# A change to a kernel

A Trainium2 kernel in raw Bass. Each change is traced through the code before it is run; then its result is given, and at the end why.

## The inputs

From the reference program:

~~~python
kernel_name = 'mk_adaln_ffn_d2_seqx_r4_25f96d'
~~~

The reference program's inputs, by name, type and shape:

~~~text
x: float32 [64, 64, 512]
itok_B_1_198: int32 [64]
itok_B_0_6: int32 [64]
L0_cond_weights: float32 [200, 64, 64]
L0_ffn_gate_w: float32 [1408, 512]
L0_ffn_up_w: float32 [1408, 512]
L0_ffn_down_w: float32 [512, 1408]
L0_ffn_gate_s: float32 [1408]
L0_ffn_up_s: float32 [1408]
L0_ffn_down_s: float32 [512]
L1_cond_W: float32 [512, 512]
L1_cond_A: float32 [8, 16, 512]
L1_cond_Bm: float32 [8, 512, 16]
L1_cond_scalings: float32 [8]
L1_ffn_weight: float32 [512, 512]
L1_ffn_bias: float32 [512]
~~~

## The kernel

This version passes the check below. Parts that the changes do not touch are left out, as marked.

~~~python
from contextlib import ExitStack
import concourse.bass as bass
from concourse import mybir
ALU = mybir.AluOpType
ACT = mybir.ActivationFunctionType
AX = mybir.AxisListType
F32 = mybir.dt.float32
F32R = mybir.dt.float32r
BF16 = mybir.dt.bfloat16
I32 = mybir.dt.int32
RMAX = bass.bass_isa.ReduceOp.max
RADD = bass.bass_isa.ReduceOp.add
P = 128
LOW_BITS = 0xFFF
ROUND = 12582912.0
EPS = 1e-5
def adaln_ffn_kernel(nc, x_rows, x_cols, mix_idx, adapter_idx, mix_w, ffn0_w, gate_s, up_s, down_s,
                     w_t, a_t, b_t, scalings, qw_t, bias, out):
    BATCHES, C, D = x_rows.shape
    N_MIX = mix_w.shape[0]
    TILES = ffn0_w.shape[1]
    KD = D // P
    TOK = 512
    NB = TOK // C
    PAIRS = NB // 2
    CHUNKS = BATCHES // NB
    RANK = P // scalings.shape[0]
    H_AT, FFN_AT = 2, 7
    SCALE_AFTER, Q_AFTER = 3, (3, 4)
    GROUPS = ((0,), (1,), (2,), (3, 4), (5, 6), (7, 8), (9, 10))
    TEST_AFTER = {0: (2,), 1: (3, 4), 2: (5,), 3: (6,), 4: (7,), 5: (8,), 6: (9,), 7: (10,)}
    HALF = TOK // 2
    MIX_BANKS = (2, 3, 0, 1)
    H_BANKS = (1, 2, 3, 1)
    FFN_BANKS = (2, 3, 0, 1)
    with ExitStack() as ctx:
        def sb(name, shape, dt):
            return ctx.enter_context(nc.sbuf_tensor(name, shape, dt))
        def sem(name):
            return ctx.enter_context(nc.semaphore(name))
# ... lines 41 to 51 left out
        xr = sb("xr", [P, PAIRS, D], F32)
        mixw = sb("mixw", [P, PAIRS, P], F32)
        y_hi = sb("y_hi", [P, KD, TOK], F32R)
        y_lo = sb("y_lo", [P, KD, TOK], F32R)
# ... lines 56 to 59 left out
        xc = sb("xc", [P, KD, TOK], F32)
# ... lines 61 to 76 left out
        ds = sb("ds", [P, KD], F32)
        bs = sb("bs", [P, KD], F32)
        mix_i = sb("mix_i", [1, BATCHES], I32)
        ad_i = sb("ad_i", [P, BATCHES], I32)
        ad_f = sb("ad_f", [P, BATCHES], F32)
        scal = sb("scal", [P, P // RANK], F32)
        part_i = sb("part_i", [P, 2], I32)
        nums_i = sb("nums_i", [P, P // RANK], I32)
        own_i = sb("own_i", [P, 1], F32)
        nums = sb("nums", [P, P // RANK], F32)
        own = sb("own", [P, P // RANK], F32)
        own_s = sb("own_s", [P, 1], F32)
        mask = sb("mask", [P, BATCHES], F32)
# ... lines 90 to 92 left out
        tile_stage = [h[:, 0:3, :], xc[:, 0:3, :], w_stage[:, 0:3, :]]
        STAGES = len(tile_stage)
        raw = nc.dram_tensor("raw", (P, TILES, 3, D), F32).ap()
        silu_warm = sb("silu_warm", [P, 1], F32)
        wsum = sb("wsum", [P, 4], F32)
        bank = [ctx.enter_context(nc.psum_tensor(f"bank{n}", [P, TOK], F32)) for n in range(4)]
        acc = [ctx.enter_context(nc.psum_tensor(f"acc{m}", [P, TOK], F32)) for m in range(KD)]
        small_in = sem("small_in")
        mix_idx_in = sem("mix_idx_in")
        ab_in = sem("ab_in")
        w_in = sem("w_in")
# ... lines 104 to 110 left out
        stored = [sem(f"stored{m}") for m in range(KD)]
        mix_done = sem("mix_done")
        gate_done = sem("gate_done")
# ... lines 114 to 117 left out
        h_done = sem("h_done")
        ffn_done = sem("ffn_done")
        y_hi_done = sem("y_hi_done")
# ... lines 121 to 124 left out
        h_out = sem("h_out")
        tile_kept = sem("tile_kept")
        silu_ready = sem("silu_ready")
        w_hi_done = sem("w_hi_done")
        mixw_zero = sem("mixw_zero")
        mask_step = sem("mask_step")
# ... lines 131 to 133 left out
        y_lo_done = sem("y_lo_done")
# ... lines 135 to 144 left out
        deq_done = sem("deq_done")
        out_done = sem("out_done")
# ... lines 147 to 150 left out
        warm_zero = sem("warm_zero")
        iota_done = sem("iota_done")
# ... lines 153 to 160 left out
        mix_idx_dram = mix_idx.rearrange("(a b) -> a b", a=1)
        def tok(c):
            return bass.ds(c * TOK, TOK)
        def toks_of(half):
            return slice(half * HALF, (half + 1) * HALF)
        def last_bank(half, m):
            return (acc, bank)[half][m][:, 0:HALF]
        def load_mix_weight(eng, c, j):
            w = eng.value_load(mix_i[0:1, bass.ds(c * NB + j, 1)], min_val=0, max_val=N_MIX - 1)
            half = slice(C * (j % 2), C * (j % 2) + C)
            eng.dma_start(mixw[half, j // 2, half],
                          mix_w[bass.ds(w, 1)].rearrange("a c d -> (a c) d")).then_inc(mixw_in[j // 2], 16)
        block = ctx.enter_context(nc.Block())
        @block.sync
        def _(sp):
            def load_rows(c):
                sp.dma_start(xr[:], xr_dram[bass.ds(c, 1)].rearrange("a p q t -> (a p) q t")).then_inc(xr_in, 16)
            def load_mix(c):
                load_rows(c)
                for j in range(NB):
                    load_mix_weight(sp, c, j)
            def load_cols(c, m):
                sp.dma_start(xc[:, m, :], x_cols[m * P:(m + 1) * P, tok(c)]).then_inc(xc_in[m], 16)
            def store(c):
                for m in range(KD):
                    sp.wait_ge(out_done, KD * c + m + 1)
                    sp.dma_start(out[m * P:(m + 1) * P, tok(c)], xc[:, m, :]).then_inc(stored[m], 16)
            def load_tile(i):
                if i >= STAGES:
                    sp.wait_ge(tested, i - STAGES + 1)
                sp.dma_start(tile_stage[i % STAGES], ffn0_w[:, i]
                             ).then_inc(tile_in[i], 16)
            def load_raw(group):
                sp.wait_ge(flag_done, group[-1] + 1)
                low_bits = sp.value_load(flags[0:1, group[-1]:group[-1] + 1].bitcast(I32))
                with sp.If(low_bits != 0):
                    for i in group:
                        sp.dma_start(raw[:, i], ffn0_w[:, i]).then_inc(raw_copied[i], 16)
                    for i in group:
                        sp.wait_ge(raw_copied[i], 16)
                        sp.dma_start(ffn0[:, i].bitcast(F32), raw[:, i]).then_inc(raw_in[i], 16)
                with sp.Else():
                    sp.nop()
            sp.dma_start(mix_i[:], mix_idx_dram).then_inc(mix_idx_in, 16)
            load_rows(0)
            load_tile(0)
            sp.wait_ge(mix_idx_in, 16)
            sp.wait_ge(mixw_zero, 1)
            for j in range(NB // 2):
# ... lines 210 to 228 left out
            load_raw(GROUPS[-1])
            def steady(c, last):
                if not last:
                    sp.wait_ge(mix_done, (c + 1) * KD)
                    load_mix(c + 1)
                store(c - 1)
                for m in range(KD):
                    sp.wait_ge(stored[m], c * 16)
                    load_cols(c, m)
            with sp.Fori(1, CHUNKS - 1) as c:
                steady(c, False)
            steady(CHUNKS - 1, True)
            c = CHUNKS - 1
            for half in range(2):
                for m in range(KD):
                    sp.wait_ge(out_done, (c + half) * KD + m + 1)
                    sp.dma_start(out[m * P:(m + 1) * P, bass.ds(c * TOK + half * HALF, HALF)],
                                 xc[:, m, toks_of(half)]).then_inc(stored[m], 16)
            for m in range(KD):
                sp.wait_ge(stored[m], (CHUNKS + 1) * 16)
        @block.tensor
        def _(pe):
            def mix_product(t, pair):
                return pe.matmul(bank[MIX_BANKS[t]][:, pair * P:(pair + 1) * P], xr[:, pair, t * P:(t + 1) * P],
                                 mixw[:, pair, :], start=True, stop=True)
            def first_mix():
                pe.wait_ge(xr_in, 16)
                for pair in range(PAIRS):
                    pe.wait_ge(mixw_in[pair], 2 * 16)
                    for t in range(KD):
                        mm = mix_product(t, pair)
                        if pair == PAIRS - 1:
                            mm.then_inc(mix_done, 1)
            def mix(c):
                pe.wait_ge(xr_in, (c + 1) * 16)
                for pair in range(PAIRS):
                    pe.wait_ge(mixw_in[pair], (c + 1) * 2 * 16)
                for t in range(KD):
                    if t == 0:
                        pe.wait_ge(hid_done, c * TILES - 1)
                    if t == 2:
                        pe.wait_ge(silu_done, c * TILES)
                    if t == 3:
                        pe.wait_ge(hid_done, c * TILES)
                    for pair in range(PAIRS):
                        mm = mix_product(t, pair)
                    mm.then_inc(mix_done, 1)
            def split_products(psum, lhs, hi, lo, exact, first, last):
                n = len(lhs)
                for k in range(n):
                    for part in (hi[k], lo[k]):
                        mm = pe.matmul(psum, lhs[k][exact], part if exact else part.bitcast(F32),
                                       start=first and k == 0 and part is hi[k],
                                       stop=last and k == n - 1 and part is lo[k])
                return mm
            def weight(i, which, k):
                w = ffn0[:, i, which, k * P:(k + 1) * P]
                return w.bitcast(F32), w
            ys_hi = [y_hi[:, k, :] for k in range(KD)]
            ys_lo = [y_lo[:, k, :] for k in range(KD)]
            def gate_up(i, exact):
                a, b = 2 * (i % 2), 2 * (i % 2) + 1
                split_products(bank[a][:], [weight(i, 0, k) for k in range(KD)], ys_hi, ys_lo, exact,
                               True, True).then_inc(gate_done, 1)
                return a, b
            def up(i, b, exact):
                split_products(bank[b][:], [weight(i, 1, k) for k in range(KD)], ys_hi, ys_lo, exact,
                               True, True).then_inc(up_done, 1)
            def down(c, i, exact):
                pe.wait_ge(hid_lo_done, c * TILES + i + 1)
                for m in range(KD):
                    mm = split_products(acc[m][:], [weight(i, 2, m)], [hid_hi[:, i % 2, :]], [hid_lo[:, i % 2, :]],
                                        exact, i == 0, i == TILES - 1)
                    if i == TILES - 1:
                        mm.then_inc(acc_done, 1)
                if i < TILES - 1:
                    mm.then_inc(down_tile, 1)
            def three(psum, whi, wlo, hi, lo, first, last):
                pe.matmul(psum, whi, hi, start=first, stop=False)
                pe.matmul(psum, whi, lo, start=False, stop=False)
                return pe.matmul(psum, wlo, hi, start=False, stop=last)
            def adapter_down(c, silu_now, last):
                pe.wait_ge(silu_done, silu_now)
                for n, k in enumerate((0, 2, 1, 3) if last else range(KD)):
                    if last and k % 2:
                        pe.wait_ge(x1_lo_odd, k // 2 + 1)
                    else:
                        pe.wait_ge(x1_lo_done, c * KD + n + 1)
                    mm = three(bank[0][:], a_hi[:, k, :], a_lo[:, k, :], x1_hi[:, k, :], x1_lo[:, k, :],
                               n == 0, n == KD - 1)
                mm.then_inc(xa_done, 1)
            def h_base(m, psum, toks):
                cols = slice(m * P, (m + 1) * P)
                for k in range(KD):
                    three(psum, w_hi[:, k, cols], w_lo[:, k, cols], x1_hi[:, k, toks], x1_lo[:, k, toks],
                          k == 0, False)
            def h_adapt(c, m, psum, toks):
                cols = slice(m * P, (m + 1) * P)
                if m == 0:
                    pe.wait_ge(xa_lo_done, c + 1)
                three(psum, b_hi[:, cols], b_lo[:, cols], xa_hi[:, toks], xa_lo[:, toks], False, True
                      ).then_inc(h_done, 1)
            def ffn_tile(m, psum, toks, q_before):
                for k in range(KD):
                    if m == 0 and k % 2 == 0:
                        pe.wait_ge(q_done, q_before + k // 2 + 1)
                    mm = pe.matmul(psum, qw[:, k, m * P:(m + 1) * P], q[:, k, toks],
                                   start=(k == 0), stop=(k == KD - 1))
                mm.then_inc(ffn_done, 1)
            every = slice(0, TOK)
            def h_tile(c, m):
                h_base(m, bank[H_BANKS[m]][:], every)
                h_adapt(c, m, bank[H_BANKS[m]][:], every)
            def chunk(c, last, exact):
                n = c * TILES
                for i in range(TILES):
                    if i == H_AT:
                        adapter_down(c - 1, n + 1, False)
                        pe.wait_ge(hid_done, n + 1)
                        h_tile(c - 1, 0)
                        pe.wait_ge(silu_done, n + 2)
                        h_tile(c - 1, 1)
                        pe.wait_ge(hid_done, n + 2)
                        h_tile(c - 1, 2)
                        pe.wait_ge(h_out, (c - 1) * KD + 1)
                        h_tile(c - 1, 3)
                    if i == FFN_AT:
                        pe.wait_ge(qw_done, 1)
                        pe.wait_ge(hid_done, n + 6)
                        ffn_tile(0, bank[FFN_BANKS[0]][:], every, 2 * (c - 1))
                        ffn_tile(1, bank[FFN_BANKS[1]][:], every, 2 * (c - 1))
                        pe.wait_ge(silu_done, n + 7)
                        ffn_tile(2, bank[FFN_BANKS[2]][:], every, 2 * (c - 1))
                        pe.wait_ge(hid_done, n + 7)
                        ffn_tile(3, bank[FFN_BANKS[3]][:], every, 2 * (c - 1))
                    if i == 0:
                        pe.wait_ge(y_lo_done, (c + 1) * KD)
                    elif i == H_AT:
                        pe.wait_ge(xa_masked, c)
                    elif i == H_AT + 1:
                        pe.wait_ge(h_out, (c - 1) * KD + 2)
                    elif i == FFN_AT:
                        pe.wait_ge(deq_done, (c - 1) * KD + 1)
                    elif i == FFN_AT + 1:
                        pe.wait_ge(deq_done, (c - 1) * KD + 3)
                    elif i > 1:
                        pe.wait_ge(silu_done, n + i - 1)
                    a, b = gate_up(i, exact)
                    if i == H_AT:
                        pe.wait_ge(h_out, (c - 1) * KD + 4)
                    elif i == H_AT + 1:
                        pe.wait_ge(h_out, (c - 1) * KD + 3)
                    elif i == FFN_AT:
                        pe.wait_ge(deq_done, (c - 1) * KD + 2)
                    elif i == FFN_AT + 1:
                        pe.wait_ge(deq_done, (c - 1) * KD + 4)
                    elif i > 1:
                        pe.wait_ge(hid_done, n + i - 1)
                    up(i, b, exact)
                    if i == 1:
                        pe.wait_ge(x1_done, c * KD)
                    if i == TILES - 1 and not last:
                        mix(c + 1)
                    if i >= 1:
                        down(c, i - 1, exact)
                down(c, TILES - 1, exact)
            first_mix()
            for group in GROUPS:
                i0, i1 = group[0], group[-1]
                pe.wait_ge(flag_done, i1 + 1)
                low_bits = pe.value_load(flags[0:1, i1:i1 + 1].bitcast(I32))
                def tiles(exact):
                    for i in group:
                        if i == 0:
                            pe.wait_ge(y_lo_done, KD)
                        if i > 1:
                            pe.wait_ge(hid_done, i - 1)
                        if not exact:
                            pe.wait_ge(raw_in[i], 16)
                        a, b = gate_up(i, exact)
                        up(i, b, exact)
                        if i == TILES - 1:
                            mix(1)
                        if i >= 1:
                            down(0, i - 1, exact)
                    if i1 == TILES - 1:
                        down(0, TILES - 1, exact)
# ... lines 416 to 428 left out
                chunk(CHUNKS - 1, True, False)
            c = CHUNKS - 1
            adapter_down(c, CHUNKS * TILES, True)
            for half in range(2):
                if half == 1:
                    pe.wait_ge(hid_done, CHUNKS * TILES)
                for m in range(KD):
                    h_base(m, last_bank(half, m), toks_of(half))
                for m in range(KD):
                    h_adapt(c, m, last_bank(half, m), toks_of(half))
            for half in range(2):
                pe.wait_ge(h_out, c * KD + (half + 1) * KD)
                for m in range(KD):
                    ffn_tile(m, last_bank(half, m), toks_of(half), 2 * (c + half))
        @block.scalar
        def _(act):
            act.wait_ge(mix_idx_in, 16)
            act.wait_ge(mixw_zero, 1)
            for j in range(NB // 2, NB):
                load_mix_weight(act, 0, j)
            def y_high(c):
                for t, b in enumerate(MIX_BANKS):
                    act.wait_ge(mix_done, c * KD + t + 1)
                    act.activation(y_hi[:, t, :], bank[b][:], ACT.Copy).then_inc(y_hi_done, 1)
            def silu(c, i, first):
                act.wait_ge(gate_done, c * TILES + i + 1)
                if not (first and i < 2):
                    act.wait_ge(hid_done, c * TILES + max(i - 1, 0))
                act.activation(gated[:, i % 2, :], bank[2 * (i % 2)][:], ACT.Silu,
                               scale=gs[:, i:i + 1]).then_inc(silu_done, 1)
            def hid_high(c, i, first):
                act.wait_ge(hid_done, c * TILES + i + 1)
                if i < 2 and not first:
                    act.wait_ge(acc_done, c * KD)
                elif i >= 2:
                    act.wait_ge(down_tile, c * (TILES - 1) + i - 1)
                act.activation(hid_hi[:, i % 2, :], hid[:, i % 2, :], ACT.Copy).then_inc(hid_hi_done, 1)
            def copy_h(n, m, psum, toks):
                act.wait_ge(h_done, n)
                act.activation(h[:, m, toks], psum, ACT.Copy).then_inc(h_out, 1)
            def keep_tile(i):
                act.wait_ge(tile_in[i], 16)
                act.activation(ffn0[:, i], tile_stage[i % STAGES], ACT.Copy).then_inc(tile_kept, 1)
            def x1_high(c):
                for m in range(KD):
                    act.wait_ge(x1_done, c * KD + m + 1)
                    act.activation(x1_hi[:, m, :], xc[:, m, :], ACT.Copy).then_inc(x1_hi_done, 1)
            def xa_high(c):
                act.wait_ge(xa_masked, c + 1)
                act.activation(xa_hi[:], xa[:], ACT.Copy).then_inc(xa_hi_done, 1)
            def chunk(c, last):
                for i in range(TILES):
                    if i == 0:
                        x1_high(c - 1)
                    if i == H_AT:
                        xa_high(c - 1)
                        for m in range(KD):
                            copy_h((c - 1) * KD + m + 1, m, bank[H_BANKS[m]][:], slice(0, TOK))
                    silu(c, i, False)
                    hid_high(c, i, False)
                if not last:
                    y_high(c + 1)
            act.wait_ge(warm_zero, 1)
            act.activation(silu_warm[:], silu_warm[:], ACT.Silu).then_inc(silu_ready, 1)
            keep_tile(0)
            y_high(0)
            keep_tile(1)
            act.wait_ge(small_in, 16 * 6)
            for i in range(TILES):
                silu(0, i, True)
                hid_high(0, i, True)
                for j in TEST_AFTER.get(i, ()):
                    keep_tile(j)
                if i == 4:
                    act.wait_ge(ab_in, 32)
                    act.activation(a_hi[:], a_stage[:], ACT.Copy).then_inc(w_hi_done, 1)
                if i == 5:
                    act.activation(b_hi[:], b_stage[:], ACT.Copy).then_inc(w_hi_done, 1)
                k = i - 7
                if 0 <= k < KD:
                    if k == 0:
                        act.wait_ge(w_in, 16)
                    act.activation(w_hi[:, k, :], w_stage[:, k, :], ACT.Copy).then_inc(w_hi_done, 1)
            y_high(1)
            with act.Fori(1, CHUNKS - 1) as c:
                chunk(c, False)
            chunk(CHUNKS - 1, True)
            x1_high(CHUNKS - 1)
            xa_high(CHUNKS - 1)
            for half in range(2):
                for m in range(KD):
                    copy_h((CHUNKS - 1 + half) * KD + m + 1, m, last_bank(half, m), toks_of(half))
        @block.vector
        def _(dve):
            def y_low(c):
                for t, b in enumerate(MIX_BANKS):
                    dve.wait_ge(y_hi_done, c * KD + t + 1)
                    dve.tensor_tensor(y_lo[:, t, :], bank[b][:], y_hi[:, t, :].bitcast(F32),
                                      ALU.subtract).then_inc(y_lo_done, 1)
            def hidden(c, i, first):
                dve.wait_ge(up_done, c * TILES + i + 1)
                dve.wait_ge(silu_done, c * TILES + i + 1)
                if not (first and i < 2):
                    dve.wait_ge(hid_lo_done, c * TILES + max(i - 1, 0))
                dve.scalar_tensor_tensor(out=hid[:, i % 2, :], in0=bank[2 * (i % 2) + 1][:], scalar=us[:, i:i + 1],
                                         in1=gated[:, i % 2, :], op0=ALU.mult, op1=ALU.mult
                                         ).then_inc(hid_done, 1)
            def x1(c):
                for m in range(KD):
                    dve.wait_ge(acc_done, c * KD + m + 1)
                    dve.wait_ge(xc_in[m], (c + 1) * 16)
                    dve.scalar_tensor_tensor(out=xc[:, m, :], in0=acc[m][:], scalar=ds[:, m:m + 1],
                                             in1=xc[:, m, :], op0=ALU.mult, op1=ALU.add).then_inc(x1_done, 1)
            def xa_mask(c):
                dve.wait_ge(xa_done, c + 1)
                of_batch = mask[:, bass.ds(c * NB, NB)].rearrange("p (b a) -> p b a", a=1).broadcast_to([P, NB, C])
                dve.tensor_tensor(xa[:].rearrange("p (b d) -> p b d", d=C),
                                  bank[0][:].rearrange("p (b d) -> p b d", d=C), of_batch,
                                  ALU.mult).then_inc(xa_masked, 1)
            every = slice(0, TOK)
            def h_max(n, toks):
                dve.wait_ge(h_out, (n + 1) * KD)
                dve.tensor_reduce(amax[:, toks], h[:, :, toks].rearrange("p m n -> p n m"), AX.X, ALU.max,
                                  apply_absolute_value=True).then_inc(amax_done, 1)
            def h_scale(n, toks):
                dve.wait_ge(amax_all_done, n + 1)
                dve.tensor_scalar(scale[:, toks], amax_all[:, toks], EPS, 1.0 / 127.0, ALU.max, ALU.mult
                                  ).then_inc(scale_done, 1)
                dve.wait_ge(scale_done, n + 1)
                dve.reciprocal(rscale[:, toks], scale[:, toks]).then_inc(rscale_done, 1)
            def quantise(n, pair, toks):
                ms = slice(2 * pair, 2 * pair + 2)
                step = 2 * n + pair + 1
                dve.wait_ge(rscale_done, n + 1)
                both = rscale[:, toks].rearrange("p (a n) -> p a n", a=1).broadcast_to([P, 2, toks.stop - toks.start])
                dve.tensor_tensor(h[:, ms, toks], h[:, ms, toks], both, ALU.mult).then_inc(q_scaled, 1)
                dve.wait_ge(q_scaled, step)
                dve.tensor_scalar(h[:, ms, toks], h[:, ms, toks], 127.0, -128.0, ALU.min, ALU.max
                                  ).then_inc(q_clipped, 1)
                dve.wait_ge(q_clipped, step)
                dve.tensor_scalar(q[:, ms, toks], h[:, ms, toks], ROUND, ROUND, ALU.add, ALU.subtract
                                  ).then_inc(q_done, 1)
            def result(n, m, psum, toks):
                dve.wait_ge(ffn_done, n * KD + m + 1)
                dve.scalar_tensor_tensor(out=deq[:, m % 2, toks], in0=psum, scalar=wsum[:, 2:3],
                                         in1=scale[:, toks], op0=ALU.mult, op1=ALU.mult).then_inc(deq_done, 1)
                dve.wait_ge(deq_done, n * KD + m + 1)
                dve.scalar_tensor_tensor(out=xc[:, m, toks], in0=deq[:, m % 2, toks], scalar=bs[:, m:m + 1],
                                         in1=xc[:, m, toks], op0=ALU.add, op1=ALU.add).then_inc(out_done, 1)
            def test_tile(i):
                low = tile_stage[i % STAGES].bitcast(I32)
                dve.wait_ge(tile_kept, i + 1)
                dve.tensor_scalar(low, low, LOW_BITS, None, ALU.bitwise_and).then_inc(low_done, 1)
                dve.wait_ge(low_done, i + 1)
                dve.tensor_reduce(inexact[:, i:i + 1], low, AX.XY, ALU.max).then_inc(inexact_done, 1)
                dve.wait_ge(inexact_done, i + 1)
                dve.tensor_reduce(inexact_to[:, i:i + 1], inexact[:, 0:i + 1], AX.X, ALU.max).then_inc(tested, 1)
            def chunk(c, last):
                x1(c - 1)
                for i in range(TILES):
                    if i == H_AT:
                        xa_mask(c - 1)
                        h_max(c - 1, every)
                    if i == FFN_AT:
                        for m in range(KD):
                            result(c - 1, m, bank[FFN_BANKS[m]][:], every)
                    hidden(c, i, False)
                    if i == SCALE_AFTER:
                        h_scale(c - 1, every)
                    for pair in range(2):
                        if i == Q_AFTER[pair]:
                            quantise(c - 1, pair, every)
                if not last:
                    y_low(c + 1)
            dve.memset(mixw[:], 0.0).then_inc(mixw_zero, 1)
            test_tile(0)
            y_low(0)
            test_tile(1)
            dve.wait_ge(iota_done, 2)
            dve.wait_ge(small_in, 16 * 6)
            dve.tensor_scalar(part_i[:, 1:2], part_i[:, 0:1], RANK.bit_length() - 1, None,
                              ALU.arith_shift_right).then_inc(mask_step, 1)
            dve.tensor_copy(nums[:], nums_i[:]).then_inc(mask_step, 1)
            dve.tensor_copy(ad_f[:], ad_i[:]).then_inc(mask_step, 1)
            dve.wait_ge(mask_step, 3)
            dve.tensor_copy(own_i[:], part_i[:, 1:2]).then_inc(mask_step, 1)
            dve.wait_ge(mask_step, 4)
            dve.scalar_tensor_tensor(out=own[:], in0=nums[:], scalar=own_i[:, 0:1], in1=scal[:],
                                     op0=ALU.is_equal, op1=ALU.mult).then_inc(mask_step, 1)
            dve.wait_ge(mask_step, 5)
            dve.tensor_reduce(own_s[:], own[:], AX.X, ALU.add).then_inc(mask_step, 1)
            dve.wait_ge(mask_step, 6)
            dve.tensor_scalar(mask[:], ad_f[:], own_i[:, 0:1], own_s[:, 0:1], ALU.is_equal, ALU.mult
                              ).then_inc(mask_step, 1)
            dve.wait_ge(mask_step, 7)
            for i in range(TILES):
                hidden(0, i, True)
                for j in TEST_AFTER.get(i, ()):
                    test_tile(j)
                if i == 8:
                    dve.wait_ge(qw_in, 16)
                    dve.tensor_reduce(wsum[:, 0:1], q_stage[:], AX.XY, ALU.add, apply_absolute_value=True
                                      ).then_inc(wsum_done, 1)
# ... lines 632 to 637 left out
                    dve.wait_ge(alpha_done, 2)
                    dve.tensor_scalar(q_stage[:], q_stage[:], wsum[:, 3:4], 1.0, ALU.mult, ALU.min
                                      ).then_inc(qw_step, 1)
            y_low(1)
            dve.wait_ge(qw_step, 1)
            dve.tensor_scalar(q_stage[:], q_stage[:], -1.0, ROUND, ALU.max, ALU.add).then_inc(qw_step, 1)
            dve.wait_ge(qw_step, 2)
            dve.tensor_scalar(qw[:], q_stage[:], -ROUND, None, ALU.add).then_inc(qw_done, 1)
            with dve.Fori(1, CHUNKS - 1) as c:
                chunk(c, False)
# ... lines 648 to 652 left out
                dve.tensor_tensor(x1_lo[:, m, :], xc[:, m, :], x1_hi[:, m, :].bitcast(F32),
                                  ALU.subtract).then_inc(x1_lo_odd, 1)
            xa_mask(c)
            for half in range(2):
                n, toks = c + half, toks_of(half)
                h_max(n, toks)
                if half == 1:
                    result(c, 0, last_bank(0, 0), toks_of(0))
                    result(c, 1, last_bank(0, 1), toks_of(0))
                h_scale(n, toks)
                quantise(n, 0, toks)
                quantise(n, 1, toks)
            for half, m in ((0, 2), (0, 3), (1, 0), (1, 1), (1, 2), (1, 3)):
                result(c + half, m, last_bank(half, m), toks_of(half))
        @block.gpsimd
        def _(pool):
            def hid_low(c, i, first):
                pool.wait_ge(hid_hi_done, c * TILES + i + 1)
                pool.tensor_tensor(hid_lo[:, i % 2, :], hid[:, i % 2, :], hid_hi[:, i % 2, :].bitcast(F32),
                                   ALU.subtract).then_inc(hid_lo_done, 1)
            def x1_low(c, ms):
                for m in ms:
                    pool.wait_ge(x1_hi_done, c * KD + m + 1)
                    pool.tensor_tensor(x1_lo[:, m, :], xc[:, m, :], x1_hi[:, m, :].bitcast(F32),
                                       ALU.subtract).then_inc(x1_lo_done, 1)
            def xa_low(c):
                pool.wait_ge(xa_hi_done, c + 1)
                pool.tensor_tensor(xa_lo[:], xa[:], xa_hi[:].bitcast(F32), ALU.subtract).then_inc(xa_lo_done, 1)
            def max_all(n, toks):
                pool.wait_ge(wsum_all, 1)
                pool.wait_ge(amax_done, n + 1)
                pool.partition_all_reduce(amax_all[:, toks], amax[:, toks], P, RMAX).then_inc(amax_all_done, 1)
            def flag(i):
                pool.wait_ge(tested, i + 1)
                pool.partition_all_reduce(flags[:, i:i + 1], inexact_to[:, i:i + 1], P, RMAX).then_inc(flag_done, 1)
            def chunk(c):
                x1_low(c - 1, range(KD - 1))
                for i in range(TILES):
                    if i == 1:
                        x1_low(c - 1, (KD - 1,))
                    if i == H_AT:
                        xa_low(c - 1)
                        max_all(c - 1, slice(0, TOK))
                    hid_low(c, i, False)
            pool.memset(silu_warm[:], 0.0).then_inc(warm_zero, 1)
            for dst, src in ((gs[:], gate_s), (us[:], up_s), (ds[:], down_s), (bs[:], bias)):
                pool.dma_start(dst, src).then_inc(small_in, 16)
            pool.dma_start(ad_i[:], adapter_idx.rearrange("(a b) -> a b", a=1).broadcast_to([P, BATCHES])
                          ).then_inc(small_in, 16)
            pool.dma_start(scal[:], scalings.rearrange("(a b) -> a b", a=1).broadcast_to([P, P // RANK])
                          ).then_inc(small_in, 16)
            pool.dma_start(a_stage[:], a_t).then_inc(ab_in, 16)
            pool.dma_start(b_stage[:], b_t).then_inc(ab_in, 16)
            pool.iota(part_i[:, 0:1], pattern=[[0, 1]], base=0, channel_multiplier=1).then_inc(iota_done, 1)
            pool.iota(nums_i[:], pattern=[[1, P // RANK]], base=0, channel_multiplier=0).then_inc(iota_done, 1)
            flag(0)
            flag(1)
            for i in range(TILES):
                hid_low(0, i, True)
                for j in TEST_AFTER.get(i, ()):
                    flag(j)
                if i == 8:
                    pool.wait_ge(wsum_done, 1)
                    pool.partition_all_reduce(wsum[:, 1:2], wsum[:, 0:1], P, RADD).then_inc(wsum_all, 1)
                if i == 5:
                    pool.wait_ge(w_hi_done, 1)
                    pool.tensor_tensor(a_lo[:], a_stage[:], a_hi[:].bitcast(F32), ALU.subtract).then_inc(w_lo_done, 1)
                if i == 6:
                    pool.wait_ge(w_hi_done, 2)
                    pool.tensor_tensor(b_lo[:], b_stage[:], b_hi[:].bitcast(F32), ALU.subtract).then_inc(w_lo_done, 1)
                k = i - 7
                if 0 <= k < KD:
                    pool.wait_ge(w_hi_done, 2 + k + 1)
                    pool.tensor_tensor(w_lo[:, k, :], w_stage[:, k, :], w_hi[:, k, :].bitcast(F32),
                                       ALU.subtract).then_inc(w_lo_done, 1)
            with pool.Fori(1, CHUNKS) as c:
                chunk(c)
            x1_low(CHUNKS - 1, (0, 2))
            xa_low(CHUNKS - 1)
            for half in range(2):
                max_all(CHUNKS - 1 + half, toks_of(half))
def kernel(x, itok_B_1_198, itok_B_0_6, L0_cond_weights, L0_ffn_gate_w, L0_ffn_up_w, L0_ffn_down_w, L0_ffn_gate_s,
           L0_ffn_up_s, L0_ffn_down_s, L1_cond_W, L1_cond_A, L1_cond_Bm, L1_cond_scalings, L1_ffn_weight, L1_ffn_bias):
    import numpy as np
# ... lines 737 to 741 left out
    def rows_in(w):
        return a(w).T.reshape(kd, P, -1).transpose(1, 0, 2)
    def by_tile(w):
        return a(w).reshape(tiles, P, kd, P).transpose(3, 0, 2, 1).reshape(P, tiles, d)
# ... lines 746 to 765 left out
    for name, v in ins.items():
        v = np.ascontiguousarray(v)
        arrays[name] = v
        args.append(nc.dram_tensor(name, v.shape, mybir.dt.from_np(v.dtype), kind="ExternalInput").ap())
    args.append(nc.dram_tensor("out", (d, batches * chans), F32, kind="ExternalOutput").ap())
# ... lines 771 to 774 left out
~~~

## The check

Each version is built for the chip and then run in the instruction-level simulator with its race detector on. The run must end, and the outputs must be finite and agree with the reference within bounds. A version can fail by a data race, a semaphore race, a deadlock, NaN or inf, wrong values, a read of memory that it has not written, or a refusal by the build. The simulator fills memory that was never written with NaN and refuses most reads of bytes that still belong to an earlier tile.

## Change 1, to the kernel above

~~~diff
--- before.py
+++ after.py
@@ -28,8 +28,9 @@
     H_AT, FFN_AT = 2, 7
     SCALE_AFTER, Q_AFTER = 3, (3, 4)
     GROUPS = ((0,), (1,), (2,), (3, 4), (5, 6), (7, 8), (9, 10))
-    TEST_AFTER = {0: (2,), 1: (3, 4), 2: (5,), 3: (6,), 4: (7,), 5: (8,), 6: (9,), 7: (10,)}
-    HALF = TOK // 2
+    TEST_AFTER = {i: (i + 3,) for i in range(TILES - 3)}
+    BLOCKS = (slice(0, 192), slice(192, 384), slice(384, 512))
+    WARM = 16
     MIX_BANKS = (2, 3, 0, 1)
     H_BANKS = (1, 2, 3, 1)
     FFN_BANKS = (2, 3, 0, 1)
@@ -93,10 +94,12 @@
         tile_stage = [h[:, 0:3, :], xc[:, 0:3, :], w_stage[:, 0:3, :]]
         STAGES = len(tile_stage)
         raw = nc.dram_tensor("raw", (P, TILES, 3, D), F32).ap()
+        pe_warm = sb("pe_warm", [P, TOK], BF16)
         silu_warm = sb("silu_warm", [P, 1], F32)
         wsum = sb("wsum", [P, 4], F32)
         bank = [ctx.enter_context(nc.psum_tensor(f"bank{n}", [P, TOK], F32)) for n in range(4)]
         acc = [ctx.enter_context(nc.psum_tensor(f"acc{m}", [P, TOK], F32)) for m in range(KD)]
+        mix_psum = [bank[b] for b in MIX_BANKS]
         small_in = sem("small_in")
         mix_idx_in = sem("mix_idx_in")
         ab_in = sem("ab_in")
@@ -161,10 +164,8 @@
         mix_idx_dram = mix_idx.rearrange("(a b) -> a b", a=1)
         def tok(c):
             return bass.ds(c * TOK, TOK)
-        def toks_of(half):
-            return slice(half * HALF, (half + 1) * HALF)
-        def last_bank(half, m):
-            return (acc, bank)[half][m][:, 0:HALF]
+        def block_psum(n, m):
+            return (acc, bank, acc)[n][m][:, 0:BLOCKS[n].stop - BLOCKS[n].start]
         def load_mix_weight(eng, c, j):
             w = eng.value_load(mix_i[0:1, bass.ds(c * NB + j, 1)], min_val=0, max_val=N_MIX - 1)
             half = slice(C * (j % 2), C * (j % 2) + C)
@@ -202,8 +203,8 @@
                 with sp.Else():
                     sp.nop()
             sp.dma_start(mix_i[:], mix_idx_dram).then_inc(mix_idx_in, 16)
+            load_tile(0)
             load_rows(0)
-            load_tile(0)
             sp.wait_ge(mix_idx_in, 16)
             sp.wait_ge(mixw_zero, 1)
             for j in range(NB // 2):
@@ -239,24 +240,24 @@
                 steady(c, False)
             steady(CHUNKS - 1, True)
             c = CHUNKS - 1
-            for half in range(2):
-                for m in range(KD):
-                    sp.wait_ge(out_done, (c + half) * KD + m + 1)
-                    sp.dma_start(out[m * P:(m + 1) * P, bass.ds(c * TOK + half * HALF, HALF)],
-                                 xc[:, m, toks_of(half)]).then_inc(stored[m], 16)
+            for n, toks in enumerate(BLOCKS):
+                for m in range(KD):
+                    sp.wait_ge(out_done, (c + n) * KD + m + 1)
+                    sp.dma_start(out[m * P:(m + 1) * P, c * TOK + toks.start:c * TOK + toks.stop],
+                                 xc[:, m, toks]).then_inc(stored[m], 16)
             for m in range(KD):
-                sp.wait_ge(stored[m], (CHUNKS + 1) * 16)
+                sp.wait_ge(stored[m], (c + len(BLOCKS)) * 16)
         @block.tensor
         def _(pe):
-            def mix_product(t, pair):
-                return pe.matmul(bank[MIX_BANKS[t]][:, pair * P:(pair + 1) * P], xr[:, pair, t * P:(t + 1) * P],
+            def mix_product(psum, t, pair):
+                return pe.matmul(psum[t][:, pair * P:(pair + 1) * P], xr[:, pair, t * P:(t + 1) * P],
                                  mixw[:, pair, :], start=True, stop=True)
             def first_mix():
                 pe.wait_ge(xr_in, 16)
                 for pair in range(PAIRS):
                     pe.wait_ge(mixw_in[pair], 2 * 16)
                     for t in range(KD):
-                        mm = mix_product(t, pair)
+                        mm = mix_product(acc, t, pair)
                         if pair == PAIRS - 1:
                             mm.then_inc(mix_done, 1)
             def mix(c):
@@ -271,11 +272,13 @@
                     if t == 3:
                         pe.wait_ge(hid_done, c * TILES)
                     for pair in range(PAIRS):
-                        mm = mix_product(t, pair)
+                        mm = mix_product(mix_psum, t, pair)
                     mm.then_inc(mix_done, 1)
-            def split_products(psum, lhs, hi, lo, exact, first, last):
+            def split_products(psum, lhs, hi, lo, exact, first, last, ready=None):
                 n = len(lhs)
                 for k in range(n):
+                    if ready is not None:
+                        pe.wait_ge(ready, k + 1)
                     for part in (hi[k], lo[k]):
                         mm = pe.matmul(psum, lhs[k][exact], part if exact else part.bitcast(F32),
                                        start=first and k == 0 and part is hi[k],
@@ -286,10 +289,10 @@
                 return w.bitcast(F32), w
             ys_hi = [y_hi[:, k, :] for k in range(KD)]
             ys_lo = [y_lo[:, k, :] for k in range(KD)]
-            def gate_up(i, exact):
+            def gate(i, exact, ready=None):
                 a, b = 2 * (i % 2), 2 * (i % 2) + 1
                 split_products(bank[a][:], [weight(i, 0, k) for k in range(KD)], ys_hi, ys_lo, exact,
-                               True, True).then_inc(gate_done, 1)
+                               True, True, ready).then_inc(gate_done, 1)
                 return a, b
             def up(i, b, exact):
                 split_products(bank[b][:], [weight(i, 1, k) for k in range(KD)], ys_hi, ys_lo, exact,
@@ -345,9 +348,11 @@
                     if i == H_AT:
                         adapter_down(c - 1, n + 1, False)
                         pe.wait_ge(hid_done, n + 1)
-                        h_tile(c - 1, 0)
+                        h_base(0, bank[H_BANKS[0]][:], every)
                         pe.wait_ge(silu_done, n + 2)
-                        h_tile(c - 1, 1)
+                        h_base(1, bank[H_BANKS[1]][:], every)
+                        h_adapt(c - 1, 0, bank[H_BANKS[0]][:], every)
+                        h_adapt(c - 1, 1, bank[H_BANKS[1]][:], every)
                         pe.wait_ge(hid_done, n + 2)
                         h_tile(c - 1, 2)
                         pe.wait_ge(h_out, (c - 1) * KD + 1)
@@ -373,7 +378,7 @@
                         pe.wait_ge(deq_done, (c - 1) * KD + 3)
                     elif i > 1:
                         pe.wait_ge(silu_done, n + i - 1)
-                    a, b = gate_up(i, exact)
+                    a, b = gate(i, exact)
                     if i == H_AT:
                         pe.wait_ge(h_out, (c - 1) * KD + 4)
                     elif i == H_AT + 1:
@@ -392,6 +397,9 @@
                     if i >= 1:
                         down(c, i - 1, exact)
                 down(c, TILES - 1, exact)
+            pe.wait_ge(warm_zero, 2)
+            for _ in range(WARM):
+                pe.matmul(bank[0][:], pe_warm[:, 0:P], pe_warm[:], start=True, stop=True)
             first_mix()
             for group in GROUPS:
                 i0, i1 = group[0], group[-1]
@@ -399,13 +407,11 @@
                 low_bits = pe.value_load(flags[0:1, i1:i1 + 1].bitcast(I32))
                 def tiles(exact):
                     for i in group:
-                        if i == 0:
-                            pe.wait_ge(y_lo_done, KD)
                         if i > 1:
                             pe.wait_ge(hid_done, i - 1)
                         if not exact:
                             pe.wait_ge(raw_in[i], 16)
-                        a, b = gate_up(i, exact)
+                        a, b = gate(i, exact, y_lo_done if i == 0 else None)
                         up(i, b, exact)
                         if i == TILES - 1:
                             mix(1)
@@ -429,27 +435,34 @@
                 chunk(CHUNKS - 1, True, False)
             c = CHUNKS - 1
             adapter_down(c, CHUNKS * TILES, True)
-            for half in range(2):
-                if half == 1:
+            for n, toks in enumerate(BLOCKS):
+                if n == 1:
                     pe.wait_ge(hid_done, CHUNKS * TILES)
-                for m in range(KD):
-                    h_base(m, last_bank(half, m), toks_of(half))
-                for m in range(KD):
-                    h_adapt(c, m, last_bank(half, m), toks_of(half))
-            for half in range(2):
-                pe.wait_ge(h_out, c * KD + (half + 1) * KD)
-                for m in range(KD):
-                    ffn_tile(m, last_bank(half, m), toks_of(half), 2 * (c + half))
+                if n == 2:
+                    pe.wait_ge(h_out, (c + 1) * KD)
+                for m in range(KD):
+                    h_base(m, block_psum(n, m), toks)
+                for m in range(KD):
+                    h_adapt(c, m, block_psum(n, m), toks)
+            for n, toks in enumerate(BLOCKS):
+                if n < 2:
+                    pe.wait_ge(h_out, (c + 3) * KD)
+                else:
+                    pe.wait_ge(deq_done, (c + 1) * KD)
+                for m in range(KD):
+                    ffn_tile(m, block_psum(n, m), toks, 2 * (c + n))
         @block.scalar
         def _(act):
+            act.wait_ge(warm_zero, 1)
+            act.activation(silu_warm[:], silu_warm[:], ACT.Silu).then_inc(silu_ready, 1)
             act.wait_ge(mix_idx_in, 16)
             act.wait_ge(mixw_zero, 1)
             for j in range(NB // 2, NB):
                 load_mix_weight(act, 0, j)
-            def y_high(c):
-                for t, b in enumerate(MIX_BANKS):
+            def y_high(c, psum):
+                for t in range(KD):
                     act.wait_ge(mix_done, c * KD + t + 1)
-                    act.activation(y_hi[:, t, :], bank[b][:], ACT.Copy).then_inc(y_hi_done, 1)
+                    act.activation(y_hi[:, t, :], psum[t][:], ACT.Copy).then_inc(y_hi_done, 1)
             def silu(c, i, first):
                 act.wait_ge(gate_done, c * TILES + i + 1)
                 if not (first and i < 2):
@@ -487,12 +500,11 @@
                     silu(c, i, False)
                     hid_high(c, i, False)
                 if not last:
-                    y_high(c + 1)
-            act.wait_ge(warm_zero, 1)
-            act.activation(silu_warm[:], silu_warm[:], ACT.Silu).then_inc(silu_ready, 1)
+                    y_high(c + 1, mix_psum)
             keep_tile(0)
-            y_high(0)
+            y_high(0, acc)
             keep_tile(1)
+            keep_tile(2)
             act.wait_ge(small_in, 16 * 6)
             for i in range(TILES):
                 silu(0, i, True)
@@ -509,21 +521,21 @@
                     if k == 0:
                         act.wait_ge(w_in, 16)
                     act.activation(w_hi[:, k, :], w_stage[:, k, :], ACT.Copy).then_inc(w_hi_done, 1)
-            y_high(1)
+            y_high(1, mix_psum)
             with act.Fori(1, CHUNKS - 1) as c:
                 chunk(c, False)
             chunk(CHUNKS - 1, True)
             x1_high(CHUNKS - 1)
             xa_high(CHUNKS - 1)
-            for half in range(2):
-                for m in range(KD):
-                    copy_h((CHUNKS - 1 + half) * KD + m + 1, m, last_bank(half, m), toks_of(half))
+            for n, toks in enumerate(BLOCKS):
+                for m in range(KD):
+                    copy_h((CHUNKS - 1 + n) * KD + m + 1, m, block_psum(n, m), toks)
         @block.vector
         def _(dve):
-            def y_low(c):
-                for t, b in enumerate(MIX_BANKS):
+            def y_low(c, psum):
+                for t in range(KD):
                     dve.wait_ge(y_hi_done, c * KD + t + 1)
-                    dve.tensor_tensor(y_lo[:, t, :], bank[b][:], y_hi[:, t, :].bitcast(F32),
+                    dve.tensor_tensor(y_lo[:, t, :], psum[t][:], y_hi[:, t, :].bitcast(F32),
                                       ALU.subtract).then_inc(y_lo_done, 1)
             def hidden(c, i, first):
                 dve.wait_ge(up_done, c * TILES + i + 1)
@@ -599,32 +611,37 @@
                         if i == Q_AFTER[pair]:
                             quantise(c - 1, pair, every)
                 if not last:
-                    y_low(c + 1)
+                    y_low(c + 1, mix_psum)
+            def make_mask():
+                dve.wait_ge(iota_done, 2)
+                dve.wait_ge(small_in, 16 * 6)
+                dve.tensor_scalar(part_i[:, 1:2], part_i[:, 0:1], RANK.bit_length() - 1, None,
+                                  ALU.arith_shift_right).then_inc(mask_step, 1)
+                dve.tensor_copy(nums[:], nums_i[:]).then_inc(mask_step, 1)
+                dve.tensor_copy(ad_f[:], ad_i[:]).then_inc(mask_step, 1)
+                dve.wait_ge(mask_step, 3)
+                dve.tensor_copy(own_i[:], part_i[:, 1:2]).then_inc(mask_step, 1)
+                dve.wait_ge(mask_step, 4)
+                dve.scalar_tensor_tensor(out=own[:], in0=nums[:], scalar=own_i[:, 0:1], in1=scal[:],
+                                         op0=ALU.is_equal, op1=ALU.mult).then_inc(mask_step, 1)
+                dve.wait_ge(mask_step, 5)
+                dve.tensor_reduce(own_s[:], own[:], AX.X, ALU.add).then_inc(mask_step, 1)
+                dve.wait_ge(mask_step, 6)
+                dve.tensor_scalar(mask[:], ad_f[:], own_i[:, 0:1], own_s[:, 0:1], ALU.is_equal, ALU.mult
+                                  ).then_inc(mask_step, 1)
+                dve.wait_ge(mask_step, 7)
             dve.memset(mixw[:], 0.0).then_inc(mixw_zero, 1)
+            dve.wait_ge(small_in, 16 * 6)
             test_tile(0)
-            y_low(0)
+            y_low(0, acc)
             test_tile(1)
-            dve.wait_ge(iota_done, 2)
-            dve.wait_ge(small_in, 16 * 6)
-            dve.tensor_scalar(part_i[:, 1:2], part_i[:, 0:1], RANK.bit_length() - 1, None,
-                              ALU.arith_shift_right).then_inc(mask_step, 1)
-            dve.tensor_copy(nums[:], nums_i[:]).then_inc(mask_step, 1)
-            dve.tensor_copy(ad_f[:], ad_i[:]).then_inc(mask_step, 1)
-            dve.wait_ge(mask_step, 3)
-            dve.tensor_copy(own_i[:], part_i[:, 1:2]).then_inc(mask_step, 1)
-            dve.wait_ge(mask_step, 4)
-            dve.scalar_tensor_tensor(out=own[:], in0=nums[:], scalar=own_i[:, 0:1], in1=scal[:],
-                                     op0=ALU.is_equal, op1=ALU.mult).then_inc(mask_step, 1)
-            dve.wait_ge(mask_step, 5)
-            dve.tensor_reduce(own_s[:], own[:], AX.X, ALU.add).then_inc(mask_step, 1)
-            dve.wait_ge(mask_step, 6)
-            dve.tensor_scalar(mask[:], ad_f[:], own_i[:, 0:1], own_s[:, 0:1], ALU.is_equal, ALU.mult
-                              ).then_inc(mask_step, 1)
-            dve.wait_ge(mask_step, 7)
+            test_tile(2)
             for i in range(TILES):
                 hidden(0, i, True)
                 for j in TEST_AFTER.get(i, ()):
                     test_tile(j)
+                if i == 6:
+                    make_mask()
                 if i == 8:
                     dve.wait_ge(qw_in, 16)
                     dve.tensor_reduce(wsum[:, 0:1], q_stage[:], AX.XY, ALU.add, apply_absolute_value=True
@@ -638,7 +655,7 @@
                     dve.wait_ge(alpha_done, 2)
                     dve.tensor_scalar(q_stage[:], q_stage[:], wsum[:, 3:4], 1.0, ALU.mult, ALU.min
                                       ).then_inc(qw_step, 1)
-            y_low(1)
+            y_low(1, mix_psum)
             dve.wait_ge(qw_step, 1)
             dve.tensor_scalar(q_stage[:], q_stage[:], -1.0, ROUND, ALU.max, ALU.add).then_inc(qw_step, 1)
             dve.wait_ge(qw_step, 2)
@@ -653,17 +670,17 @@
                 dve.tensor_tensor(x1_lo[:, m, :], xc[:, m, :], x1_hi[:, m, :].bitcast(F32),
                                   ALU.subtract).then_inc(x1_lo_odd, 1)
             xa_mask(c)
-            for half in range(2):
-                n, toks = c + half, toks_of(half)
-                h_max(n, toks)
-                if half == 1:
-                    result(c, 0, last_bank(0, 0), toks_of(0))
-                    result(c, 1, last_bank(0, 1), toks_of(0))
-                h_scale(n, toks)
-                quantise(n, 0, toks)
-                quantise(n, 1, toks)
-            for half, m in ((0, 2), (0, 3), (1, 0), (1, 1), (1, 2), (1, 3)):
-                result(c + half, m, last_bank(half, m), toks_of(half))
+            for n, toks in enumerate(BLOCKS):
+                h_max(c + n, toks)
+                if n == len(BLOCKS) - 1:
+                    for m in range(KD):
+                        result(c, m, block_psum(0, m), BLOCKS[0])
+                h_scale(c + n, toks)
+                quantise(c + n, 0, toks)
+                quantise(c + n, 1, toks)
+            for n, toks in enumerate(BLOCKS[1:], 1):
+                for m in range(KD):
+                    result(c + n, m, block_psum(n, m), toks)
         @block.gpsimd
         def _(pool):
             def hid_low(c, i, first):
@@ -695,6 +712,7 @@
                         max_all(c - 1, slice(0, TOK))
                     hid_low(c, i, False)
             pool.memset(silu_warm[:], 0.0).then_inc(warm_zero, 1)
+            pool.memset(pe_warm[:], 0.0).then_inc(warm_zero, 1)
             for dst, src in ((gs[:], gate_s), (us[:], up_s), (ds[:], down_s), (bs[:], bias)):
                 pool.dma_start(dst, src).then_inc(small_in, 16)
             pool.dma_start(ad_i[:], adapter_idx.rearrange("(a b) -> a b", a=1).broadcast_to([P, BATCHES])
@@ -707,6 +725,7 @@
             pool.iota(nums_i[:], pattern=[[1, P // RANK]], base=0, channel_multiplier=0).then_inc(iota_done, 1)
             flag(0)
             flag(1)
+            flag(2)
             for i in range(TILES):
                 hid_low(0, i, True)
                 for j in TEST_AFTER.get(i, ()):
@@ -729,8 +748,8 @@
                 chunk(c)
             x1_low(CHUNKS - 1, (0, 2))
             xa_low(CHUNKS - 1)
-            for half in range(2):
-                max_all(CHUNKS - 1 + half, toks_of(half))
+            for n, toks in enumerate(BLOCKS):
+                max_all(CHUNKS - 1 + n, toks)
 def kernel(x, itok_B_1_198, itok_B_0_6, L0_cond_weights, L0_ffn_gate_w, L0_ffn_up_w, L0_ffn_down_w, L0_ffn_gate_s,
            L0_ffn_up_s, L0_ffn_down_s, L1_cond_W, L1_cond_A, L1_cond_Bm, L1_cond_scalings, L1_ffn_weight, L1_ffn_bias):
     import numpy as np
~~~

### Trace

1. Hunks in order.
 - Constants: `TEST_AFTER` becomes {0:(3,), ..., 7:(10,)} with TILES = 11; `BLOCKS` is 192, 192, 128 columns; `WARM` is 16.
 - Buffers: `pe_warm` [128,512] BF16; `mix_psum`; `block_psum` gives acc, bank, acc.
 - SP: `load_tile(0)` precedes `load_rows(0)`; final stores go by three blocks; final count is `c + len(BLOCKS)`.
 - PE: first mix goes into `acc`; `gate` takes `ready`; `h_base(0)`, `h_base(1)`, then both adapts; warm matmuls into bank[0]; three-block tail.
 - ACT: early Silu; `keep_tile(2)` before the loop; `y_high` takes psum; copies by block.
 - DVE: `y_low` takes psum; `make_mask` at i = 6; `small_in` wait first; `test_tile(2)` early; tail by block.
 - Pool: memset of `pe_warm`, `flag(2)` early, three `max_all`.

2. New operand. `pool.memset(pe_warm[:], 0.0).then_inc(warm_zero, 1)` is the second increment. PE waits `warm_zero, 2`, so all 512 columns are written before the first read. Stationary is 128x128 and moving 128x512, both BF16; the output is one 2 KiB fp32 bank. ACT's `wait_ge(warm_zero, 1)` needs the first memset. Can the second increment meet it alone? Both come from one engine, whose queue the Trainium skill's PSUM page calls strict FIFO. Its GPSIMD page says the cores may overlap consecutive instructions, but an instruction completes only when all eight cores are done, and each core works through them in order. The first completes first.

3. Space. `pe_warm` adds 1024 bytes per partition. Many SBUF declarations are left out, so the total cannot be formed. PSUM stays at 4 + 4 banks; no semaphore is added.

4. First mix. PE writes acc[t] for each pair, and only the last pair increments `mix_done`. At t = 0 the last write of acc[0] is over; PE moves to acc[1] while ACT copies acc[0], and DVE trails ACT through `y_hi_done`. Could ACT and DVE read one bank together? `y_low` for t waits `y_hi_done` t+1, so ACT has finished that bank. No pair of engines meets in a bank.

5. Reuse of acc. `down(0, 0)` overwrites acc[0..3] with start=True. Are the `y_low` reads over? The tile 0 gate waits `y_lo_done` 1, 2, 3, 4 in program order on PE, before `down(0,0)`. Count 4 covers every DVE read and, through `y_hi_done`, every ACT read. At k, the gate reads y_hi[k] and y_lo[k], both complete at count k+1. The gate writes bank[0], previously touched only by PE's warm matmuls; `start=True` on `part is hi[k]` resets it. `up(0)` follows count 4. Bank[2] and bank[3] for tile 1 have no earlier user.

6. Tile stages. Tiles 0, 1, 2 use h, xc, w_stage and need no `tested` wait. DVE before the loop now needs `tile_kept` 3, and ACT runs `keep_tile(0)`, `y_high(0)`, `keep_tile(1)`, `keep_tile(2)`. Could this form a cycle? `y_high(0)` needs only PE's first mix; `keep_tile(2)` needs `tile_in[2]`. The SP order is left out in part (lines 210 to 228). The printed `load_tile(2)` has no wait, and a `load_raw` before it would need flags whose tests come earlier on DVE. Pool does flag(0), flag(1), flag(2) in the same order as DVE's tests 0, 1, 2.

7. Loop of the first chunk. After i = 0 all three engines process tile 3: keep, test, flag. `load_tile(3)` waits `tested` 1, met early. After i = 1, tile 4; previously 3 and 4. After i = 7, tile 10. Group (3,4) waits `flag_done` 5, produced after `hid_low(0,1)`; PE has by then issued tile 1's gate and up in group (1,). Group (9,10) waits 11, given after i = 7, whose tile is in group (7,8). The threshold indices i+1 match, since tests still run 0 to 10 in order. No cycle.

8. Moved waits. `make_mask` keeps its seven `mask_step` waits, and `mask` is first read by `xa_mask(0)` in chunk 1, after i = 6 of chunk 0. `small_in` 96 is now waited at the DVE start, after `mixw_zero`; Pool's six DMAs depend on nothing from DVE. `us` is thus covered for `hidden`. ACT's early Silu waits only for Pool's first memset. Its `load_mix_weight` calls follow, still behind `mixw_zero`.

9. Steady chunk, H_AT, with c = 1, n = 11. `h_base(0)` writes bank[1] after `hid_done` 12; `h_base(1)` writes bank[2] after `silu_done` 13, when ACT has read gate 1. Two groups are open, but in different banks, so neither start=True clears the other's bits. `h_adapt(0, 0)` waits `xa_lo_done` 1. Does anything behind it feed that? PE's `adapter_down` precedes it; DVE reaches `xa_mask` after `hidden(1,1)`, whose up product PE issued before H_AT. ACT's `silu(1,1)` precedes `xa_high`. Progress holds. `h_done` still rises in order 0, 1, 2, 3.

10. Tail, h products; c = CHUNKS-1. Block 0 goes to acc[:,0:192], free because `adapter_down` waits for low parts made after `x1`. Block 1 goes to bank[:,0:192] after `hid_done` of all tiles. Bank[0] also holds the adapter product read by `xa_mask`: block 0's `h_adapt` at m = 0 waited `xa_lo_done` c+1, after that read. Block 2 goes to acc[:,0:128] after `h_out` (c+1)*4, when ACT has copied all of block 0. ACT's three sets of copies wait `h_done` 4c+1 to 4c+12, matching twelve increments.

11. Tail, FFN. Blocks 0 and 1 wait `h_out` (c+3)*4, so every copy from acc, including block 2's, is over before acc is overwritten. Block 2 waits `deq_done` (c+1)*4. Earlier chunks gave 4c, and DVE's four block 0 results supply 4 more; acc is then read out. Can DVE be stuck there? At n = 2 it needs `h_out` (c+3)*4, which comes from ACT with no FFN dependence, then `ffn_done` 4c+1 to 4c+4. PE's block 0 needs q_done 2c+1 and 2c+2, already given. Block 1 needs 2c+3 and 2c+4, given at n = 1. Block 2 needs 2c+5 and 2c+6, produced after the block 0 results. The chain is open.

12. Tail buffers. h, amax, scale, q and xc are split by disjoint columns 0–191, 192–383, 384–511. Results run m = 0..3 per block; `deq[:, m % 2]` is rewritten at m+2 after the wait on m+1's `deq_done`, which follows m's last read on the in-order Vector engine. Pool's `max_all` waits `amax_done` c+1, c+2, c+3, each incremented once.

13. Stores. SP waits `out_done` (c+n)*4+m+1, matching DVE's order. Each `stored[m]` has c steady increments plus three: (c+3)*16, the final wait. Column ranges are c*512 + 0..192, 192..384, 384..512, covering all. No intermediate count of these in-flight stores is waited on, so the shared-semaphore hazard described by the Trainium skill's DMA page does not arise.

14. Weighing. The riskiest new access is the first mix in acc, overwritten by `down(0, 0)`; it is closed by `pe.wait_ge(ready, k + 1)` reaching 4. The acc-bank-acc rotation closes by `h_out` and `deq_done`. What remains is the unformed SBUF total and the unseen SP order. The forecast is that the version passes.

Verdict before the run: it passes the check (chance of passing: 86 in 100).

### Result

The version passed the check.

## Why change 1 passed

A near version failed with a data race:

~~~text
PsumBankConflict: PSUM bank conflict (core 0): PE WRITE(acc0) and the earlier Activation READ(acc0) both use PSUM bank 4, partitions 0-31, and nothing orders them: the earlier instruction is Activation instruction #299 and engine PE is only synchronized with Activation instructions through #298.
Prior Instruction I-3822 : ACT Activation wait:S[h_done]>=29 out=[dt.float32@h_set:[[2048, 128], [1, 192]]] in=[dt.float32@acc0_set:[[512, 128], [1, 192]], 0, 1, 0] func=ActivationFunctionType.Copy  update:S[h_out]++1
[cut]
~~~

From that version to this one:

~~~diff
--- before.py
+++ after.py
@@ -166,7 +166,5 @@
             return bass.ds(c * TOK, TOK)
         def block_psum(n, m):
-            size = BLOCKS[n].stop - BLOCKS[n].start
-            start = 0 if n < 2 else TOK // 2
-            return (acc, bank, acc)[n][m][:, start:start + size]
+            return (acc, bank, acc)[n][m][:, 0:BLOCKS[n].stop - BLOCKS[n].start]
         def load_mix_weight(eng, c, j):
             w = eng.value_load(mix_i[0:1, bass.ds(c * NB + j, 1)], min_val=0, max_val=N_MIX - 1)
@@ -441,4 +439,6 @@
                 if n == 1:
                     pe.wait_ge(hid_done, CHUNKS * TILES)
+                if n == 2:
+                    pe.wait_ge(h_out, (c + 1) * KD)
                 for m in range(KD):
                     h_base(m, block_psum(n, m), toks)
@@ -446,5 +446,8 @@
                     h_adapt(c, m, block_psum(n, m), toks)
             for n, toks in enumerate(BLOCKS):
-                pe.wait_ge(h_out, (c + n + 1) * KD)
+                if n < 2:
+                    pe.wait_ge(h_out, (c + 3) * KD)
+                else:
+                    pe.wait_ge(deq_done, (c + 1) * KD)
                 for m in range(KD):
                     ffn_tile(m, block_psum(n, m), toks, 2 * (c + n))
@@ -671,11 +674,11 @@
                 h_max(c + n, toks)
                 if n == len(BLOCKS) - 1:
-                    for m in range(2):
+                    for m in range(KD):
                         result(c, m, block_psum(0, m), BLOCKS[0])
                 h_scale(c + n, toks)
                 quantise(c + n, 0, toks)
                 quantise(c + n, 1, toks)
-            for n, toks in enumerate(BLOCKS):
-                for m in range(2 if n == 0 else 0, KD):
+            for n, toks in enumerate(BLOCKS[1:], 1):
+                for m in range(KD):
                     result(c + n, m, block_psum(n, m), toks)
         @block.gpsimd
~~~

The weakest place is the last chunk's rotation acc, bank, acc: block 2's products go into the accumulator banks that held block 0. The deciding rule is in the message: both accesses `use PSUM bank 4, partitions 0-31, and nothing orders them`. The PSUM skill page agrees that another address in the same bank and quadrant still collides.

The near version gave block 2 columns from `TOK // 2`, apart from block 0's 192 columns but in the same bank. It had no wait before that product. The message shows ACT waiting `h_done` 29 and reading 192 columns of acc0; 29 = 4·7 + 1 is block 0, m = 0, with c = 7. The PE write is likely block 2's `h_base(0, ...)`, since the near version's FFN products already waited for `h_out` 32.

Here `pe.wait_ge(h_out, (c + 1) * KD)` at n == 2 waits for 32, which covers all four block 0 copies, so shared columns are safe. Block 0's FFN then waits `(c + 3) * KD` = 40, after block 2's copies. Block 2's FFN waits `deq_done` 32, after DVE has read block 0's four results. The last two waits guard the same hazard; their absence alone was not run.

On a chip. No chip run of this version is shown, and a pass in the simulator leaves that open.

The trace in hindsight. The forecast was right. Steps 10 and 11 decided it, naming the `h_out` and `deq_done` waits that guard the reused banks. Step 8 is false in "keeps its seven `mask_step` waits": there are five, for 3, 4, 5, 6 and 7, over seven increments. Step 6 is false in "The printed `load_tile(2)`": that call is not printed, only the function, which skips its wait for i = 2. Step 6 also rested on left-out SP lines and step 3 on left-out allocations; the pass settles both doubts for the build and the simulator only.

To carry over. When a change puts several token blocks in the same PSUM banks, check for each PE write that a wait covers the last ACT or DVE read of that whole bank and quadrant; disjoint columns do not separate them.
